# A change to a kernel

A Trainium2 kernel in raw Bass. Each change is traced through the code before it is run; then its result is given, and at the end why.

## The inputs

From the reference program:

~~~python
kernel_name = 'mk_adj_resnorm_d4_adj_r2_eb3fc4'
~~~

The reference program's inputs, by name, type and shape:

~~~text
x: float32 [64, 128, 128]
adj: float32 [128, 128]
L0_gnn_W1: float32 [256, 128]
L0_gnn_b1: float32 [256]
L0_gnn_g1: float32 [256]
L0_gnn_be1: float32 [256]
L0_gnn_W2: float32 [128, 256]
L0_gnn_b2: float32 [128]
L0_gnn_g2: float32 [128]
L0_gnn_be2: float32 [128]
L1_gnn_W1: float32 [128, 128]
L1_gnn_b1: float32 [128]
L1_gnn_W2: float32 [128, 128]
L1_gnn_b2: float32 [128]
L2_gnn_W_lin: float32 [128, 128]
L2_gnn_W_val: float32 [128, 128]
L2_gnn_a: float32 [4, 32]
L2_gnn_W_out: float32 [128, 128]
L2_gnn_src: int32 [256]
L2_gnn_dst: int32 [256]
L3_gnn_Wg0: float32 [128, 128]
L3_gnn_bg0: float32 [128]
L3_gnn_Wg1: float32 [128, 128]
L3_gnn_bg1: float32 [128]
L3_gnn_Wih: float32 [4, 512, 128]
L3_gnn_Whh: float32 [4, 512, 128]
L3_gnn_bih: float32 [4, 512]
L3_gnn_bhh: float32 [4, 512]
~~~

## The kernel

This version passes the check below. Parts that the changes do not touch are left out, as marked.

~~~python
from contextlib import ExitStack
import numpy as np
import concourse.bass as bass
from concourse import mybir
F32 = mybir.dt.float32
I32 = mybir.dt.int32
ALU = mybir.AluOpType
ACT = mybir.ActivationFunctionType
AX = mybir.AxisListType
P = 128
B = 64
TB = 4
TW = TB * P
PAIRS = B // TB // 2
E = 256
EC = E // P
HEADS = 4
DH = P // HEADS
HID = 256
EPS = 1e-5
SKIPS = 4
GATES = 4
HALF = P // 2
SPLITS = (P // 8 - 1, P // 4 - 1, P // 2 - 1)
SWEEPS = 16
POLISHED = (9, 11, 13, 15)
STEPS_BEFORE = 32
SHIFT = 0.9
NORM = 0.5
ROOT1, ROOT2, ROOT3, ROOT4 = -0.4969282, 0.34260187, -0.1923232, 0.05388586
SPREAD = 1e25
FLOOR = 1e-12
TINY = 1e-30
A_AGG, A_COPY, A_HID, A_STATS = 0, 1, 2, 3
BN_ONE, B_RELU, B_OUT, B_KEEP, B_STATS = 19, 22, 23, 24, 25
BN_TWO, C_STAGE, C_TURN, C_ADD, C_SCALE, C_WRITE = 40, 43, 44, 45, 47, 48
TILES = 2 * PAIRS
AT_TURNED, AT_PRODUCTS, AT_LEVEL, AT_Q = (1, 11), (2, 12), (3, 13), (8, 19)
AT_REMOVED, AT_ROW, AT_SPREAD, AT_SIGN, AT_BACK = 9, 10, 20, 21, 22
BIG = 1e30
CREDIT = 3
DEFLATED = 5e-6
WB_W1, WB_W2, WB_LIN, WB_VAL, WB_OUT, WB_ADJ, WB_IH, WB_HH = 0, 2, 4, 5, 6, 7, 8, 24
WBLOCKS = 40
VR_B1, VR_G1, VR_BE1, VR_B2, VR_G2, VR_BE2, VR_L1B1, VR_A, VR_BIH, VR_BHH = 0, 2, 4, 6, 7, 8, 9, 10, 11, 27
VROWS = 43
C_ID, C_ID15, C_SIDE, C_TAIL, C_IOTA, C_PROBE, C_IDX, C_UP, C_LOW = 0, 128, 256, 384, 512, 768, 769, 770, 834
CCOLS = 898
# ... lines 49 to 63 left out
def steps_of(turn):
    if turn < STEPS_BEFORE // 4:
        return list(range(4 * turn, 4 * turn + 4)) + [None]
    if turn == STEPS_BEFORE // 4:
        return [None] * 5
    first = STEPS_BEFORE + sum(5 if t in POLISHED else 4 for t in range(STEPS_BEFORE // 4 + 1, turn))
    return [first + n for n in range(4)] + [first + 4 if turn in POLISHED else None]
# ... lines 71 to 90 left out
def graph_layers(nc, a, out):
    with ExitStack() as ctx:
        def sb(name, shape, dt=F32):
            return ctx.enter_context(nc.sbuf_tensor(name, shape, dt))
        def sem(name):
            return ctx.enter_context(nc.semaphore(name))
        x = sb("x", [P, B, P])
        hid_t = [sb(f"hid_t{k}", [P, B, P]) for k in range(2)]
        feat_t = sb("feat_t", [P, B, P])
        w_nat = hid_t[0]
        w_t = sb("w_t", [P, WBLOCKS, P])
        con = sb("con", [P, CCOLS])
        v_rows = sb("v_rows", [VROWS, P])
        v_cols = sb("v_cols", [P, VROWS])
# ... lines 105 to 116 left out
        xs, at, ht, ms, ys = [[sb(f"{n}{u}", [P, TB, P]) for u in range(2)] for n in ("xs", "at", "ht", "ms", "ys")]
# ... lines 118 to 170 left out
        BATCHES = {2: 8, 3: 8, 4: 16}
        bank = [ctx.enter_context(nc.psum_tensor(f"bank{k}", [P, TW], F32)) for k in range(8)]
        pa, ph, pm, py = bank[0:2], bank[2:4], bank[4:6], bank[6:8]
# ... lines 174 to 181 left out
        l0_in, l0_mid = bank[2:4], (bank[4], bank[7])
# ... lines 183 to 238 left out
        def _(pe):
# ... lines 240 to 299 left out
            def l0_aggregate(n):
# ... lines 301 to 303 left out
                if n > 1:
                    pe.wait_ge(s["l0_agg_sb"], n - 1)
                for b in range(TB):
                    t = mm(l0_in[n % 2][:, b * P:(b + 1) * P], x[:, n * TB + b, :], ahat_t[:, :], start=True, stop=True)
                t.then_inc(s["l0_agg"], 1)
            def l0_hidden(n):
                pe.wait_ge(s["l0_agg_sb"], n + 1)
                for k in range(2):
                    if n:
                        pe.wait_ge(s["l0_hid_sb"], 2 * n + k - 1)
                    mm(l0_mid[k][:, :], w_t[:, WB_W1 + k, :], at[n % 2][:, :, :], start=True, stop=True).then_inc(s["l0_hid"], 1)
            def l0_out(n):
                pe.wait_ge(s["l0_relu"], 2 * n + 2)
                if n > 1:
                    pe.wait_ge(s["l0_out_sb"], n - 1)
                mm(l0_in[n % 2][:, :], w_t[:, WB_W2, :], ht[n % 2][:, :, :], start=True, stop=False)
                mm(l0_in[n % 2][:, :], w_t[:, WB_W2 + 1, :], ms[n % 2][:, :, :], start=False, stop=True).then_inc(s["l0_out"], 1)
            def l0_turned(n):
                pe.wait_ge(s["l0_norm"], n + 1)
# ... lines 323 to 325 left out
                    t = tr(l0_in[n % 2][:, b * P:(b + 1) * P], xs[n % 2][:, b, :], ident)
                t.then_inc(s["l0_turned"], 1)
            def beside(slot):
                if 0 <= slot - A_HID < TILES:
                    l0_hidden(slot - A_HID)
                if 0 <= slot - A_AGG < TILES:
                    l0_aggregate(slot - A_AGG)
                if 0 <= slot - B_OUT < TILES:
                    l0_out(slot - B_OUT)
                if 0 <= slot - C_TURN < TILES:
                    l0_turned(slot - C_TURN)
            def pe_w(i):
                pe.wait_ge(s["j_v_sb"], i + 1)
                pe.wait_ge(s["j_vt_sb"], i + 1)
                mm(j_w, lap[:, :], v_nat, start=True, stop=True).then_inc(s["j_w"], 1)
            def pe_off(i):
                pe.wait_ge(s["j_w_sb"], i + 1)
                mm(j_off, v_nat, jw_sb, start=True, stop=False)
                mm(j_off, jw_sb, v_nat, start=False, stop=True).then_inc(s["j_off"], 1)
                pe.wait_ge(s["j_vw"], i + 1)
                mm(j_drow, ones[:, :], jvw, start=True, stop=True)
                mm(j_dcol, jvw, ones[:, 0:1], start=True, stop=True).then_inc(s["j_d"], 1)
            def pe_turn(i):
                pe.wait_ge(s["j_b"], i + 1)
                tr(j_bt, jb, ident).then_inc(s["j_bt"], 1)
            def pe_y(i):
                pe.wait_ge(s["j_x"], i + 1)
                mm(j_y, jx, jx, start=True, stop=True).then_inc(s["j_y"], 1)
                mm(j_v1, ident, v_t, start=True, stop=False)
                mm(j_v1, jx, v_t, start=False, stop=True).then_inc(s["j_v1"], 1)
            def pe_y2(i):
                pe.wait_ge(s["j_y_sb"], i + 1)
                mm(j_y2, jy_sb, jy_sb, start=True, stop=True)
                mm(j_y2_dve, jy_sb, jy_sb, start=True, stop=True).then_inc(s["j_y2"], 1)
            def pe_f(i):
                pe.wait_ge(s["j_y2_sb"], i + 1)
                pe.wait_ge(s["j_p1"], i + 1)
                mm(j_f, jy2_sb, jp1, start=True, stop=True).then_inc(s["j_f"], 1)
            def pe_v(i):
                pe.wait_ge(s["j_v1_sb"], i + 1)
                pe.wait_ge(s["j_f_sb"], i + 1)
                mm(j_v, jv1_sb, jf_sb, start=True, stop=True).then_inc(s["j_v"], 1)
                mm(j_vt, jf_sb, jv1_sb, start=True, stop=True).then_inc(s["j_vt"], 1)
            def pe_gram(i):
                pe.wait_ge(s["j_m"], 3 * POLISHED.index(i) + 2)
                mm(j_vv, v_nat, v_nat, start=True, stop=True).then_inc(s["j_vv"], 1)
            def pe_polish(i):
                pe.wait_ge(s["j_m"], 3 * POLISHED.index(i) + 3)
                mm(j_v, v_t, jm, start=True, stop=True).then_inc(s["j_v"], 1)
                mm(j_vt, jm, v_t, start=True, stop=True).then_inc(s["j_vt"], 1)
            def pe_rows(h):
                if h is None or h == HALF - 1:
                    return
                k = h + 1
                pe.wait_ge(s["h_col"], h + 1)
                pe.wait_ge(s["h_copied"], h + 1)
                if h == STEPS_BEFORE:
                    pe.wait_ge(s["h_c"], h + 1)
                mm(h_a[:, k:P], ident[:, k:k + 1], a_sb[:, k:P], start=True, stop=True).then_inc(s["h_a"], 1)
                mm(h_y[:, k:P], c_col, a_sb[:, k:P], start=True, stop=True).then_inc(s["h_rows"], 1)
            def pe_rank(h):
                if h is None or h in (STEPS_BEFORE - 1, HALF - 1):
                    return
                k = h + 1
                pv = vp_row[h % 4][:, 1, :]
                pe.wait_ge(s["h_a_row"], h + 1)
                mm(h_mat[:, k:P], ident, a_sb[:, k:P], start=True, stop=False)
                pe.wait_ge(s["h_w"], h + 1)
                mm(h_mat[:, k:P], pv, w_row[:, k:P], start=False, stop=False)
                mm(h_mat[:, k:P], w_row, pv[:, k:P], start=False, stop=True).then_inc(s["h_rank"], 1)
# ... lines 396 to 404 left out
            def pe_solve(n, done, level, levels):
                pe.wait_ge(s["basis_n_sb"], done + level + 1)
                if level:
                    pe.wait_ge(s["basis_z_sb"], done + level)
                z = solved[0:n, :] if level else kept[0:n, 1, :]
                nn, nt = wy_n[0:n, 0:n], wy_n[0:n, HALF:HALF + n]
                t = mm(k_big[0:n, :], nt, z, start=True, stop=True)
                if level < levels - 1:
                    mm(k_n[0:n, 0:n], nt, nn, start=True, stop=True)
                    t = mm(k_nt[0:n, 0:n], nn, nt, start=True, stop=True)
                t.then_inc(s["basis_pe"], 1)
            def pe_basis(n, done):
                pe.wait_ge(s["basis_z_sb"], done)
                mm(k_big, kept[0:n, 0, :], solved[0:n, :], start=True, stop=True).then_inc(s["basis_pe"], 1)
# ... lines 419 to 432 left out
            def jacobi_turn(i):
                h0, h1, h2, h3, h4 = steps_of(i)
                pe_rows(h0)
                pe_w(i)
                beside(4 * i)
                pe_rank(h0)
                pe_off(i)
                pe_rows(h1)
                beside(4 * i + 1)
                pe_rank(h1)
                pe_rows(h2)
                pe_turn(i)
                beside(4 * i + 2)
                pe_rank(h2)
                pe_y(i)
                pe_rows(h3)
                pe_y2(i)
                beside(4 * i + 3)
                pe_f(i)
                pe_rank(h3)
                pe_v(i)
                if i in POLISHED:
                    pe_rows(h4)
                    pe_gram(i)
                    pe_rank(h4)
                    pe_polish(i)
            def removal_turn(i):
                n = STEPS_BEFORE
                pe_w(i)
                beside(4 * i)
                pe_kept_turned(n, 0)
                pe_off(i)
                pe_kept_products(n, 0)
                pe_solve(n, 0, 0, 5)
                beside(4 * i + 1)
                pe_solve(n, 0, 1, 5)
                pe_turn(i)
                pe_solve(n, 0, 2, 5)
                beside(4 * i + 2)
                pe_y(i)
                pe_solve(n, 0, 3, 5)
                pe_y2(i)
                pe_solve(n, 0, 4, 5)
                pe_f(i)
                pe_basis(n, 5)
                pe_v(i)
                beside(4 * i + 3)
                pe_removal()
                pe_new_row()
            def eigenvectors():
                pe.wait_ge(s["eig_start"], 1)
                for i in range(SWEEPS):
                    if i == STEPS_BEFORE // 4:
                        removal_turn(i)
                    else:
                        jacobi_turn(i)
                pe_kept_turned(HALF, 1)
                pe_kept_products(HALF, 1)
                for level in range(6):
                    pe_solve(HALF, 5, level, 6)
                pe_basis(HALF, 11)
                pe.wait_ge(s["e_signs"], 3)
                mm(pa[0][:, 0:3], ones[0:1, :], hs[0:1, 18:21], start=True, stop=True).then_inc(s["basis_pe"], 1)
# ... lines 496 to 677 left out
        def _(act):
# ... lines 679 to 711 left out
            def stager(name, used, size):
                def stage(j):
                    for u in range(2):
                        if not isinstance(j, int) or j:
                            act.wait_ge(s[used], 2 * j + u - 1)
                        f(xs[u][:, 0:size, :], x[:, bass.ds((2 * j + u) * size, size), :], ACT.Copy).then_inc(s[name], 1)
                return stage
            def roots(nb, tile):
# ... lines 720 to 732 left out
                weights_stored()
                act.wait_ge(s["log_in"], 1)
                f(log_a[:, :], sc[:, 10:12], ACT.Ln).then_inc(s["log_done"], 1)
            def l0_hidden(n):
                if n == 0:
                    act.wait_ge(s["cols_stored"], 1)
                for k in range(2):
                    act.wait_ge(s["l0_hid"], 2 * n + k + 1)
                    f(hid_t[k][:, n * TB:(n + 1) * TB, :], l0_mid[k][:, :], ACT.Identity,
                      bias=v_cols[:, VR_B1 + k:VR_B1 + k + 1]).then_inc(s["l0_hid_sb"], 1)
            def l0_root(k):
                act.wait_ge(s["bn_var"], k + 1)
                f(sc[:, 27 + k:28 + k], sc[:, 27 + k:28 + k], ACT.Sqrt).then_inc(s["bn_std"], 1)
            def l0_relu(n):
                act.wait_ge(s["bn_ready"], 1)
                if n > 1:
                    act.wait_ge(s["l0_out"], n - 1)
                for k in range(2):
                    f((ht if k == 0 else ms)[n % 2][:, :, :], hid_t[k][:, n * TB:(n + 1) * TB, :], ACT.Relu,
                      bias=bn[:, 2 * k + 1:2 * k + 2], scale=bn[:, 2 * k:2 * k + 1]).then_inc(s["l0_relu"], 1)
            def l0_norm(n):
                act.wait_ge(s["bn_ready"], 2)
                if n > 1:
                    act.wait_ge(s["l0_turned"], n - 1)
                f(xs[n % 2][:, :, :], feat_t[:, n * TB:(n + 1) * TB, :], ACT.Identity,
                  bias=bn[:, 5:6], scale=bn[:, 4:5]).then_inc(s["l0_norm"], 1)
            def l0_deviation(n):
                act.wait_ge(s["ln_var"], n + 1)
                f(l0_rs[:, n % 4, :], l0_rs[:, n % 4, :], ACT.Sqrt).then_inc(s["ln_std"], 1)
            def l0_written(n):
                act.wait_ge(s["ln_scale"], n + 1)
                for b in range(TB):
                    t = f(x[:, n * TB + b, :], l0_sum[n % 4][:, b, :], ACT.Identity,
                          scale=l0_rs[:, n % 4, b:b + 1], bias=l0_shift[:, n % 4, b:b + 1])
                t.then_inc(s["x_ready"], 1)
            def beside(slot):
                if 0 <= slot - A_HID - 1 < TILES:
                    l0_hidden(slot - A_HID - 1)
                if slot == BN_ONE + 1:
                    l0_root(0)
                    l0_root(1)
                if slot == BN_TWO + 1:
                    l0_root(2)
                if 0 <= slot - C_WRITE < TILES:
                    l0_written(slot - C_WRITE)
                if 0 <= slot - C_ADD - 1 < TILES:
                    l0_deviation(slot - C_ADD - 1)
                if 0 <= slot - B_RELU < TILES:
                    l0_relu(slot - B_RELU)
                if 0 <= slot - C_STAGE < TILES:
                    l0_norm(slot - C_STAGE)
            def act_w(i):
                act.wait_ge(s["j_w"], i + 1)
                f(jw_sb, j_w, ACT.Copy).then_inc(s["j_w_sb"], 1)
            def act_off(i):
                act.wait_ge(s["j_off"], i + 1)
                f(josq, j_off, ACT.Square).then_inc(s["j_osq"], 1)
            def act_dif(i):
                act.wait_ge(s["j_dif"], i + 1)
                f(jdsq, jdif, ACT.Square).then_inc(s["j_dsq"], 1)
                f(jsign, jdif, ACT.Sign, scale=SPREAD)
                f(jabs, jdif, ACT.Abs).then_inc(s["j_sign"], 1)
            def act_hyp(i):
                act.wait_ge(s["j_sum"], i + 1)
                f(jhyp, jhyp, ACT.Sqrt).then_inc(s["j_hyp"], 1)
            def act_row_norm(i):
                act.wait_ge(s["j_t"], i + 1)
                link(f(jsign, jt, ACT.Square, accum_out=js[:, 0:1]))
                link(f(js[:, 2:3], js[:, 0:1], ACT.Sqrt, scale=1.0 / NORM ** 2))
                f(js[:, 3:4], js[:, 2:3], ACT.Sqrt).then_inc(s["j_root"], 1)
            def act_y(i):
                act.wait_ge(s["j_y"], i + 1)
                act.wait_ge(s["j_v1"], i + 1)
                f(jy_sb, j_y, ACT.Copy).then_inc(s["j_y_sb"], 1)
            def act_y2(i):
                act.wait_ge(s["j_y2"], i + 1)
                f(jy2_sb, j_y2, ACT.Copy).then_inc(s["j_y2_sb"], 1)
                f(jv1_sb, j_v1, ACT.Copy).then_inc(s["j_v1_sb"], 1)
            def act_vt(i, polished):
                before = sum(t < i for t in POLISHED)
                act.wait_ge(s["j_vt"], i + before + polished + 1)
                t = f(v_t, j_vt, ACT.Copy)
                if polished or i not in POLISHED:
                    t.then_inc(s["j_vt_sb"], 1)
                else:
                    t.then_inc(s["j_m"], 1)
            def act_vector(h):
                if h is None or h >= HALF:
                    return
                lead = vp_row[h % 4][:, 0, h + 1:h + 2]
                act.wait_ge(s["h_c"], h + 1)
                link(f(scalar(h, LEAD2), lead, ACT.Square, scale=2.0))
                act.wait_ge(s["h_sum"], h + 1)
                f(scalar(h, NORM2), scalar(h, SUM), ACT.Sqrt, scale=4.0, bias=scalar(h, LEAD2)).then_inc(s["h_norm"], 1)
            def act_matrix(h):
                if h is None or h >= HALF - 1 or h == STEPS_BEFORE - 1:
                    return
                k = h + 2
                act.wait_ge(s["h_rank"], h + 1)
                f(c_col, h_mat[:, h + 1:h + 2], ACT.Copy, scale=con[:, C_TAIL + h:C_TAIL + h + 1]).then_inc(s["h_col"], 1)
                f(a_sb[:, k:P], h_mat[:, k:P], ACT.Copy).then_inc(s["h_copied"], 1)
            def act_row(h):
                if h is None or h == HALF - 1:
                    return
                k = h + 1
                act.wait_ge(s["h_a"], h + 1)
                f(a_row[h % 2][:, k:P], h_a[:, k:P], ACT.Copy).then_inc(s["h_a_row"], 1)
            def act_step(h):
                if h is None:
                    return
                act_matrix(h)
                if h != STEPS_BEFORE - 1:
                    act_vector(h + 1)
            def act_kept_turned(call):
                act.wait_ge(s["basis_pe"], AT_TURNED[call])
                f(wy_t, k_big, ACT.Copy).then_inc(s["basis_turned_sb"], 1)
            def act_solve(n, call, level):
                act.wait_ge(s["basis_pe"], AT_LEVEL[call] + level)
                link(f(wy_n[0:n, 0:n], k_n[0:n, 0:n], ACT.Copy))
                f(wy_n[0:n, HALF:HALF + n], k_nt[0:n, 0:n], ACT.Copy).then_inc(s["basis_n_sb"], 1)
            def jacobi_turn(i):
                h0, h1, h2, h3, h4 = steps_of(i)
                act_row(h0)
                act_w(i)
                beside(4 * i)
                act_step(h0)
                act_off(i)
                act_dif(i)
                act_row(h1)
                act_hyp(i)
                beside(4 * i + 1)
                if h1 is not None:
                    act_matrix(h1)
                act_row_norm(i)
                if h1 is not None:
                    act_vector(h1 + 1)
                act_row(h2)
                beside(4 * i + 2)
                act_matrix(h2)
                act_y(i)
                if h2 is not None:
                    act_vector(h2 + 1)
                act_row(h3)
                act_y2(i)
                beside(4 * i + 3)
                act_step(h3)
                act_vt(i, 0)
                if i in POLISHED:
                    act_row(h4)
                    act_step(h4)
                    act_vt(i, 1)
            def removal_turn(i):
                n = STEPS_BEFORE
                act_w(i)
                beside(4 * i)
                act_kept_turned(0)
                act_off(i)
                act_dif(i)
                act_hyp(i)
                act_solve(n, 0, 0)
                beside(4 * i + 1)
                act_row_norm(i)
                act_solve(n, 0, 1)
                act_solve(n, 0, 2)
                act_y(i)
                beside(4 * i + 2)
                act_solve(n, 0, 3)
                act_y2(i)
                act_vt(i, 0)
                beside(4 * i + 3)
                act.wait_ge(s["basis_pe"], AT_REMOVED)
                f(c_col, h_mat[:, n:n + 1], ACT.Copy, scale=con[:, C_TAIL + n - 1:C_TAIL + n]).then_inc(s["h_col"], 1)
                f(a_sb[:, n + 1:P], h_mat[:, n + 1:P], ACT.Copy).then_inc(s["h_copied"], 1)
                act_vector(n)
            def eigenvectors():
                link.flat()
                act.wait_ge(s["eig_start"], 1)
                f(v_t, ident, ACT.Copy).then_inc(s["j_vt_sb"], 1)
                act_vector(0)
                for i in range(SWEEPS):
                    if i == STEPS_BEFORE // 4:
                        removal_turn(i)
                    else:
                        jacobi_turn(i)
                act_kept_turned(1)
                for level in range(5):
                    act_solve(HALF, 1, level)
            def layer1():
                def fetched(j):
                    for u in range(2):
                        act.wait_ge(s["l1_agg"], 2 * j + u + 1)
                        f(at[u][:, :, :], pa[u][:, :], ACT.Copy).then_inc(s["l1_agg_sb"], 1)
                def work(j, fetch):
                    for u in range(2):
                        act.wait_ge(s["l1_hid"], 2 * j + u + 1)
                        f(ht[u][:, :, :], ph[u][:, :], ACT.Relu, bias=v_cols[:, VR_L1B1:VR_L1B1 + 1]).then_inc(s["l1_hid_sb"], 1)
                    fetch()
                behind(PAIRS, fetched, work, lambda j: roots(TB, 16 + 2 * j))
# ... lines 931 to 1060 left out
        def _(dve):
# ... lines 1062 to 1112 left out
            def graph_matrices():
                DEG, DG, DINV, DHAT, RS_, POS = [sc[:, k:k + 1] for k in (0, 1, 2, 3, 8, 4)]
# ... lines 1115 to 1138 left out
            def edges():
# ... lines 1140 to 1146 left out
                for c in range(EC):
                    SRC, KEY, RANK = s_col[:, c:c + 1], rank[:, 0, c:c + 1], rank[:, 1, c:c + 1]
# ... lines 1149 to 1180 left out
                dve.sem_inc(s["log_in"], 1)
                dve.wait_ge(s["edge_adj"], 2)
                copy(rowsum_t[:, :], py[0][0:1, 0:P]).then_inc(s["rowsum_ready"], 1)
            def l0_copy(n):
                dve.wait_ge(s["l0_agg"], n + 1)
                if n > 1:
                    dve.wait_ge(s["l0_hid"], 2 * n - 2)
                copy(at[n % 2][:, :, :], l0_in[n % 2][:, :]).then_inc(s["l0_agg_sb"], 1)
            def l0_stats(n):
                dve.wait_ge(s["l0_hid_sb"], 2 * n + 2)
                for k in range(2):
                    dve.bn_stats(st[:, k, n, :], hid_t[k][:, n * TB:(n + 1) * TB, :])
            def l0_moments(k, half):
                mean_var, std = sc[:, 12 + 2 * half:14 + 2 * half], sc[:, 27 + k:28 + k]
                link(dve.bn_aggr(mean_var, st[:, half, :, :].rearrange("p a b -> p (a b)")))
                ts(std, mean_var[:, 1:2], EPS, None, ALU.add).then_inc(s["bn_var"], 1)
            def l0_factors(k, half, col, g, be):
                mean, std = sc[:, 12 + 2 * half:13 + 2 * half], sc[:, 27 + k:28 + k]
                dve.wait_ge(s["bn_std"], k + 1)
                link(dve.reciprocal(std, std))
                link(tt(bn[:, col:col + 1], std, v_cols[:, g:g + 1], ALU.mult))
                link(tt(sc[:, 30:31], mean, bn[:, col:col + 1], ALU.mult))
                link(tt(bn[:, col + 1:col + 2], v_cols[:, be:be + 1], sc[:, 30:31], ALU.subtract))
            def l0_kept(n):
                dve.wait_ge(s["l0_out"], n + 1)
                ts(feat_t[:, n * TB:(n + 1) * TB, :], l0_in[n % 2][:, :].rearrange("p (a b) -> p a b", a=TB),
                   v_cols[:, VR_B2:VR_B2 + 1], None, ALU.add).then_inc(s["l0_out_sb"], 1)
            def l0_kept_stats(n):
                dve.wait_ge(s["l0_out_sb"], n + 1)
                dve.bn_stats(st[:, 0, n, :], feat_t[:, n * TB:(n + 1) * TB, :])
            def l0_added(n):
# ... lines 1212 to 1214 left out
                y, part_ = l0_sum[n % 4], st[:, n % 2, 4 * (n // 2 % 2):4 * (n // 2 % 2) + 4, :]
                tt(y[:, :, :], x[:, n * TB:(n + 1) * TB, :], l0_in[n % 2][:, :].rearrange("p (a b) -> p a b", a=TB), ALU.add)                    .then_inc(s["l0_added"], 1)
                dve.wait_ge(s["l0_added"], n + 1)
                for b in range(TB):
# ... lines 1219 to 1227 left out
                link(dve.reciprocal(l0_rs[:, n % 4, :], l0_rs[:, n % 4, :]))
                stt(l0_shift[:, n % 4, :], l0_mv[:, n % 4, :, 0], -1.0, l0_rs[:, n % 4, :], ALU.mult, ALU.mult)                    .then_inc(s["ln_scale"], 1)
            def beside(slot):
                if 0 <= slot - A_COPY < TILES:
                    l0_copy(slot - A_COPY)
                if 0 <= slot - A_STATS - 1 < TILES:
                    l0_stats(slot - A_STATS - 1)
                if slot == BN_ONE + 1:
                    link(dve.memset(sc[:, 20:21], 0.0))
                    l0_moments(0, 0)
                    l0_moments(1, 1)
                if slot == BN_ONE + 2:
                    l0_factors(0, 0, 0, VR_G1, VR_BE1)
                    l0_factors(1, 1, 2, VR_G1 + 1, VR_BE1 + 1)
                    dve.sem_inc(s["bn_ready"], 1)
                if 0 <= slot - B_KEEP < TILES:
                    l0_kept(slot - B_KEEP)
                if 0 <= slot - B_STATS < TILES:
                    l0_kept_stats(slot - B_STATS)
                if slot == BN_TWO + 1:
                    link(dve.memset(sc[:, 20:21], 0.0))
                    l0_moments(2, 0)
                if slot == BN_TWO + 2:
                    l0_factors(2, 0, 4, VR_G2, VR_BE2)
                    dve.sem_inc(s["bn_ready"], 1)
                if 0 <= slot - C_SCALE < TILES:
                    l0_scale(slot - C_SCALE)
                if 0 <= slot - C_ADD < TILES:
                    l0_added(slot - C_ADD)
            COL = lambda k: hs[:, k:k + 1]
            KEEP = sc[:, 21:22]
            def dve_dif(i):
                dve.wait_ge(s["j_d"], i + 1)
                stt(jdif, j_drow, j_dcol, con[:, C_SIDE:C_SIDE + P], ALU.subtract, ALU.add).then_inc(s["j_dif"], 1)
            def dve_sum(i):
                dve.wait_ge(s["j_osq"], i + 1)
                dve.wait_ge(s["j_dsq"], i + 1)
                stt(jhyp, jdsq, FLOOR, josq, ALU.add, ALU.add).then_inc(s["j_sum"], 1)
                dve.wait_ge(s["j_sign"], i + 1)
                link.mark(tt(jos, j_off, jsign, ALU.mult))
            def dve_tangents(i):
                dve.wait_ge(s["j_hyp"], i + 1)
                link(tt(jt, jabs, jhyp, ALU.add))
                link(dve.reciprocal(jhyp, jt))
                tt(jt, jos, jhyp, ALU.mult).then_inc(s["j_t"], 1)
            def dve_rows_scaled(i):
                dve.wait_ge(s["j_root"], i + 1)
                link(ts(js[:, 1:2], js[:, 3:4], 1.0, None, ALU.max))
                link(dve.reciprocal(js[:, 4:5], js[:, 1:2]))
                ts(jb, jt, js[:, 4:5], None, ALU.mult).then_inc(s["j_b"], 1)
            def dve_x(i):
                dve.wait_ge(s["j_bt"], i + 1)
                ts(jx, j_bt, js[:, 4:5], -1.0, ALU.mult, ALU.mult).then_inc(s["j_x"], 1)
            def dve_base(i):
                dve.wait_ge(s["j_y_sb"], i + 1)
                link.mark(stt(jb0, jy_sb, ROOT1, ident, ALU.mult, ALU.add))
            def dve_quartic(i):
                dve.wait_ge(s["j_y2"], i + 1)
                stt(jp1, j_y2_dve, ROOT4 / ROOT3, jy_sb, ALU.mult, ALU.add).then_inc(s["j_p1"], 1)
                dve.wait_ge(s["j_y2_sb"], i + 1)
                link.settle()
                link(stt(jb0, jy2_sb, ROOT2, jb0, ALU.mult, ALU.add))
            def dve_f(i):
                dve.wait_ge(s["j_f"], i + 1)
                stt(jf_sb, j_f, ROOT3, jb0, ALU.mult, ALU.add).then_inc(s["j_f_sb"], 1)
            def dve_v(i, polished):
                before = sum(t < i for t in POLISHED)
                dve.wait_ge(s["j_v"], i + before + polished + 1)
                t = copy(v_nat, j_v)
                if polished or i not in POLISHED:
                    t.then_inc(s["j_v_sb"], 1)
                else:
                    t.then_inc(s["j_m"], 1)
            def dve_half(i):
                dve.wait_ge(s["j_vv"], POLISHED.index(i) + 1)
                stt(jm, j_vv, -0.5, con[:, C_ID15:C_ID15 + P], ALU.mult, ALU.add).then_inc(s["j_m"], 1)
            def dve_reflected(h):
                if h is None:
                    return
                k = h + 1
                vp = vp_row[h % 4]
                v, pv = vp[:, 0, :], vp[:, 1, :]
                if h < HALF - 1:
                    dve.wait_ge(s["h_rows"], h + 1)
                    dve.wait_ge(s["h_a_row"], h + 1)
                    dve.wait_ge(s["h_sigma"], h + 1)
                    link(stt(z_row[:, k:P], a_row[h % 2][:, k:P], scalar(h, SIGMA), h_y[:, k:P], ALU.mult, ALU.add))
                dve.wait_ge(s["h_half"], h + 1)
                link(dve.reciprocal(scalar(h, INV), scalar(h, HALFSQ)))
                ts(pv[:, k:P], v[:, k:P], scalar(h, INV), None, ALU.mult).then_inc(s["h_pv"], 1)
                if h == HALF - 1:
                    return
                dve.wait_ge(s["h_pv"], h + 1)
                link(dve.tensor_tensor_reduce(e_vec[:, k:P], pv[:, k:P], z_row[:, k:P], 0.5, 0.0, ALU.mult, ALU.add,
                                              hs[0:1, 16:17]))
                stt(w_row[:, k:P], v[:, k:P], hs[0:1, 16:17], z_row[:, k:P], ALU.mult, ALU.subtract).then_inc(s["h_w"], 1)
                dve.wait_ge(s["h_w"], h + 1)
                if h == STEPS_BEFORE - 1:
                    return
                stt(e_vec[:, k + 1:P], w_row[:, k + 1:P], pv[:, k:k + 1], a_row[h % 2][:, k + 1:P], ALU.mult, ALU.add)\
                    .then_inc(s["h_read"], 1)
            def dve_next(h):
                if h is None or h in (STEPS_BEFORE - 1, HALF - 1):
                    return
                k = h + 1
                pv, c_next = vp_row[h % 4][:, 1, :], vp_row[(h + 1) % 4][:, 0, :]
                dve.wait_ge(s["h_read"], h + 1 if h < STEPS_BEFORE else h)
                if h >= 3:
                    dve.wait_ge(s[f"h_kept{(h + 1) % 4}"], 16 * ((h + 1) // 4))
                stt(c_next[:, k + 1:P], pv[:, k + 1:P], w_row[:, k:k + 1], e_vec[:, k + 1:P], ALU.mult, ALU.add)\
                    .then_inc(s["h_c"], 1)
                squares(h + 1)
            def squares(h):
                dve.wait_ge(s["h_c"], h + 1)
                c = vp_row[h % 4][:, 0, h + 2:P]
                dve.tensor_tensor_reduce(e_vec[:, h + 2:P], c, c, 1.0, 0.0, ALU.mult, ALU.add, scalar(h, SUM))\
                    .then_inc(s["h_sum"], 1)
            def dve_kept_products(n, call):
                dve.wait_ge(s["basis_pe"], AT_PRODUCTS[call])
                link(tt(wy_n[0:n, 0:n], k_n[0:n, 0:n], con[0:n, C_UP:C_UP + n], ALU.mult))
                tt(wy_n[0:n, HALF:HALF + n], k_nt[0:n, 0:n], con[0:n, C_LOW:C_LOW + n], ALU.mult).then_inc(s["basis_n_sb"], 1)
            def dve_solve(n, call, level):
                dve.wait_ge(s["basis_pe"], AT_LEVEL[call] + level)
                z = solved[0:n, :] if level else kept[0:n, 1, :]
                tt(solved[0:n, :], k_big[0:n, :], z, ALU.add).then_inc(s["basis_z_sb"], 1)
                dve.wait_ge(s["basis_z_sb"], 5 * call + level + 1)
            def dve_isolated():
                dve.wait_ge(s["basis_pe"], AT_Q[0])
                link(tt(isolated_q[:, :], k_big, ident, ALU.subtract))
                link(ts(isolated_s[:, :], isolated_q[:, :], iso_back, None, ALU.mult))
                ts(isolated_q[:, :], isolated_q[:, :], iso, None, ALU.mult).then_inc(s["basis_iso"], 1)
            def dve_new_row():
                h = STEPS_BEFORE
                dve.wait_ge(s["basis_pe"], AT_ROW)
                dve.wait_ge(s[f"h_kept{h % 4}"], 16 * (h // 4))
                copy(vp_row[h % 4][:, 0, h + 1:P], k_row[:, h + 1:P]).then_inc(s["h_c"], 1)
                squares(h)
            def jacobi_turn(i):
                h0, h1, h2, h3, h4 = steps_of(i)
                dve_reflected(h0)
                dve_next(h0)
                dve_dif(i)
                beside(4 * i)
                dve_sum(i)
                dve_reflected(h1)
                dve_tangents(i)
                dve_next(h1)
                beside(4 * i + 1)
                dve_rows_scaled(i)
                dve_reflected(h2)
                dve_x(i)
                dve_next(h2)
                beside(4 * i + 2)
                dve_base(i)
                dve_quartic(i)
                dve_reflected(h3)
                dve_f(i)
                dve_next(h3)
                beside(4 * i + 3)
                dve_v(i, 0)
                if i in POLISHED:
                    dve_reflected(h4)
                    dve_half(i)
                    dve_next(h4)
                    dve_v(i, 1)
            def removal_turn(i):
                n = STEPS_BEFORE
                dve_dif(i)
                beside(4 * i)
                dve_kept_products(n, 0)
                dve_sum(i)
                dve_tangents(i)
                dve_solve(n, 0, 0)
                beside(4 * i + 1)
                dve_solve(n, 0, 1)
                dve_rows_scaled(i)
                dve_solve(n, 0, 2)
                dve_x(i)
                beside(4 * i + 2)
                dve_base(i)
                dve_solve(n, 0, 3)
                dve_quartic(i)
                dve_solve(n, 0, 4)
                dve_f(i)
                dve_isolated()
                dve_v(i, 0)
                beside(4 * i + 3)
                dve_new_row()
            def eigenvectors():
                link(ts(tmp[:, 0:P], lap[:, :], 0.0, None, ALU.not_equal))
                link(dve.tensor_reduce(KEEP, tmp[:, 0:P], AX.X, ALU.add))
                link(ts(iso, KEEP, 0.0, None, ALU.is_equal))
                link(ts(iso_shift, iso, SHIFT, None, ALU.mult))
                link(ts(iso_back, iso, -SHIFT, None, ALU.mult))
                link(stt(a_sb[:, :], ident, iso_shift, lap[:, :], ALU.mult, ALU.add))
                link(copy(v_nat, ident))
                for k in range(4):
                    link(dve.memset(vp_row[k], 0.0))
                link(dve.memset(w_row, 0.0))
                link(dve.memset(kept[:, :, :], 0.0))
                link(tt(COL(22), con[:, C_TAIL:C_TAIL + 1], ident[:, 1:2], ALU.add))
                copy(vp_row[0][:, 0, 1:P], a_sb[0:1, 1:P]).then_inc(s["h_c"], 1)
                dve.sem_inc(s["eig_start"], 1)
                dve.sem_inc(s["j_v_sb"], 1)
                dve.sem_inc(s["h_copied"], 1)
                squares(0)
                tt(c_col, a_sb[:, 0:1], COL(22), ALU.mult).then_inc(s["h_col"], 1)
                for i in range(SWEEPS):
                    if i == STEPS_BEFORE // 4:
                        removal_turn(i)
                    else:
                        jacobi_turn(i)
                dve_kept_products(HALF, 1)
                for level in range(6):
                    dve_solve(HALF, 1, level)
                dve.wait_ge(s["basis_pe"], AT_Q[1])
                for k, m in enumerate(SPLITS):
                    link(tt(q_cols[:, 2 * k:2 * k + 2], ident[:, m:m + 2], k_big[:, m:m + 2], ALU.subtract))
                link(copy(q_cols[:, 6:7], con[:, C_PROBE:C_PROBE + 1]))
                dve.wait_ge(s["basis_pe"], AT_SPREAD)
                link(ts(sc[:, 16:19], pa[0][:, 0:3], 0.0, 2.0, ALU.is_ge, ALU.mult))
                link(ts(sc[:, 16:19], sc[:, 16:19], 1.0, None, ALU.subtract))
                dve.wait_ge(s["j_v_sb"], SWEEPS + 1)
                dve.wait_ge(s["j_vt_sb"], SWEEPS + 1)
                dve.sem_inc(s["signs_dve"], 1)
# ... lines 1453 to 1629 left out
_INS = ["x", "adj", "L0_gnn_W1", "L0_gnn_b1", "L0_gnn_g1", "L0_gnn_be1", "L0_gnn_W2", "L0_gnn_b2", "L0_gnn_g2",
# ... lines 1631 to 1633 left out
def kernel(**inputs):
# ... lines 1635 to 1642 left out
    for name, value in given.items():
        v = _np.ascontiguousarray(value)
        arrays[f"in_{name}"] = v
        args[name] = nc.dram_tensor(f"in_{name}", v.shape, _mybir.dt.from_np(v.dtype), kind="ExternalInput").ap()
    out = nc.dram_tensor("out_0", (B, P, P), F32, kind="ExternalOutput").ap()
# ... lines 1648 to 1651 left out
~~~

## The check

Each version is built for the chip and then run in the instruction-level simulator with its race detector on. The run must end, and the outputs must be finite and agree with the reference within bounds. A version can fail by a data race, a semaphore race, a deadlock, NaN or inf, wrong values, a read of memory that it has not written, or a refusal by the build. The simulator fills memory that was never written with NaN and refuses most reads of bytes that still belong to an earlier tile. The race detector takes semaphore waits and drains, with what follows from them, as order. Queue order serves between TensorE's matmuls and transposes, except in the row-tile case below; on another engine it does not order a compute instruction's write after an earlier compute instruction's read, whatever the distance. It also counts as data races, when nothing orders them, two engines on one PSUM bank and 32-partition quadrant, reads included; two matmuls from different row tiles of one tiling mode into one bank and quadrant; and two Pool instructions in which different Q7 cores both read or both write the same 16 partitions, the cores being counted from each operand's start partition. A wait on an engine's compute instruction covers its earlier compute instructions. Most reads of SBUF or PSUM bytes last written under another tensor's name are refused, padding included.

## Change 1, to the kernel above

~~~diff
--- before.py
+++ after.py
@@ -31,9 +31,9 @@
 SPREAD = 1e25
 FLOOR = 1e-12
 TINY = 1e-30
-A_AGG, A_COPY, A_HID, A_STATS = 0, 1, 2, 3
-BN_ONE, B_RELU, B_OUT, B_KEEP, B_STATS = 19, 22, 23, 24, 25
-BN_TWO, C_STAGE, C_TURN, C_ADD, C_SCALE, C_WRITE = 40, 43, 44, 45, 47, 48
+A_AGG, A_COPY, A_HID0, A_HID1, A_SAVE0, A_SAVE1, A_STATS = 0, 1, 1, 2, 2, 3, 4
+BN_ONE, B_RELU, B_OUT, B_KEEP, B_STATS = 20, 22, 23, 24, 25
+BN_TWO, C_STAGE, C_TURN, C_ADD, C_ROOT, C_SCALE, C_WRITE = 41, 43, 44, 45, 46, 47, 48
 TILES = 2 * PAIRS
 AT_TURNED, AT_PRODUCTS, AT_LEVEL, AT_Q = (1, 11), (2, 12), (3, 13), (8, 19)
 AT_REMOVED, AT_ROW, AT_SPREAD, AT_SIGN, AT_BACK = 9, 10, 20, 21, 22
@@ -306,12 +306,11 @@
                 for b in range(TB):
                     t = mm(l0_in[n % 2][:, b * P:(b + 1) * P], x[:, n * TB + b, :], ahat_t[:, :], start=True, stop=True)
                 t.then_inc(s["l0_agg"], 1)
-            def l0_hidden(n):
+            def l0_hidden(n, k):
                 pe.wait_ge(s["l0_agg_sb"], n + 1)
-                for k in range(2):
-                    if n:
-                        pe.wait_ge(s["l0_hid_sb"], 2 * n + k - 1)
-                    mm(l0_mid[k][:, :], w_t[:, WB_W1 + k, :], at[n % 2][:, :, :], start=True, stop=True).then_inc(s["l0_hid"], 1)
+                if n:
+                    pe.wait_ge(s["l0_hid_sb"], 2 * n + k - 1)
+                mm(l0_mid[k][:, :], w_t[:, WB_W1 + k, :], at[n % 2][:, :, :], start=True, stop=True).then_inc(s["l0_hid"], 1)
             def l0_out(n):
                 pe.wait_ge(s["l0_relu"], 2 * n + 2)
                 if n > 1:
@@ -326,14 +325,21 @@
                     t = tr(l0_in[n % 2][:, b * P:(b + 1) * P], xs[n % 2][:, b, :], ident)
                 t.then_inc(s["l0_turned"], 1)
             def beside(slot):
-                if 0 <= slot - A_HID < TILES:
-                    l0_hidden(slot - A_HID)
+                if slot is None:
+                    return
+                if 0 <= slot - A_HID1 < TILES:
+                    l0_hidden(slot - A_HID1, 1)
                 if 0 <= slot - A_AGG < TILES:
                     l0_aggregate(slot - A_AGG)
                 if 0 <= slot - B_OUT < TILES:
                     l0_out(slot - B_OUT)
                 if 0 <= slot - C_TURN < TILES:
                     l0_turned(slot - C_TURN)
+            def behind_rank(slot):
+                if slot is None:
+                    return
+                if 0 <= slot - A_HID0 < TILES:
+                    l0_hidden(slot - A_HID0, 0)
             def pe_w(i):
                 pe.wait_ge(s["j_v_sb"], i + 1)
                 pe.wait_ge(s["j_vt_sb"], i + 1)
@@ -342,6 +348,7 @@
                 pe.wait_ge(s["j_w_sb"], i + 1)
                 mm(j_off, v_nat, jw_sb, start=True, stop=False)
                 mm(j_off, jw_sb, v_nat, start=False, stop=True).then_inc(s["j_off"], 1)
+            def pe_diagonals(i):
                 pe.wait_ge(s["j_vw"], i + 1)
                 mm(j_drow, ones[:, :], jvw, start=True, stop=True)
                 mm(j_dcol, jvw, ones[:, 0:1], start=True, stop=True).then_inc(s["j_d"], 1)
@@ -434,51 +441,55 @@
                 h0, h1, h2, h3, h4 = steps_of(i)
                 pe_rows(h0)
                 pe_w(i)
-                beside(4 * i)
+                beside(h0)
+                pe_off(i)
                 pe_rank(h0)
-                pe_off(i)
+                pe_diagonals(i)
+                behind_rank(h0)
                 pe_rows(h1)
-                beside(4 * i + 1)
+                beside(h1)
                 pe_rank(h1)
+                behind_rank(h1)
                 pe_rows(h2)
                 pe_turn(i)
-                beside(4 * i + 2)
+                beside(h2)
                 pe_rank(h2)
                 pe_y(i)
+                behind_rank(h2)
                 pe_rows(h3)
                 pe_y2(i)
-                beside(4 * i + 3)
+                beside(h3)
                 pe_f(i)
                 pe_rank(h3)
                 pe_v(i)
+                behind_rank(h3)
                 if i in POLISHED:
                     pe_rows(h4)
+                    beside(h4)
                     pe_gram(i)
                     pe_rank(h4)
                     pe_polish(i)
+                    behind_rank(h4)
             def removal_turn(i):
                 n = STEPS_BEFORE
                 pe_w(i)
-                beside(4 * i)
                 pe_kept_turned(n, 0)
                 pe_off(i)
                 pe_kept_products(n, 0)
+                pe_diagonals(i)
                 pe_solve(n, 0, 0, 5)
-                beside(4 * i + 1)
                 pe_solve(n, 0, 1, 5)
+                pe_solve(n, 0, 2, 5)
                 pe_turn(i)
-                pe_solve(n, 0, 2, 5)
-                beside(4 * i + 2)
+                pe_solve(n, 0, 3, 5)
                 pe_y(i)
-                pe_solve(n, 0, 3, 5)
+                pe_solve(n, 0, 4, 5)
                 pe_y2(i)
-                pe_solve(n, 0, 4, 5)
+                pe_basis(n, 5)
                 pe_f(i)
-                pe_basis(n, 5)
-                pe_v(i)
-                beside(4 * i + 3)
                 pe_removal()
                 pe_new_row()
+                pe_v(i)
             def eigenvectors():
                 pe.wait_ge(s["eig_start"], 1)
                 for i in range(SWEEPS):
@@ -733,13 +744,17 @@
                 weights_stored()
                 act.wait_ge(s["log_in"], 1)
                 f(log_a[:, :], sc[:, 10:12], ACT.Ln).then_inc(s["log_done"], 1)
-            def l0_hidden(n):
+            def l0_copy(n):
+                act.wait_ge(s["l0_agg"], n + 1)
+                if n > 1:
+                    act.wait_ge(s["l0_hid"], 2 * n - 2)
+                f(at[n % 2][:, :, :], l0_in[n % 2][:, :], ACT.Copy).then_inc(s["l0_agg_sb"], 1)
+            def l0_hidden(n, k):
                 if n == 0:
                     act.wait_ge(s["cols_stored"], 1)
-                for k in range(2):
-                    act.wait_ge(s["l0_hid"], 2 * n + k + 1)
-                    f(hid_t[k][:, n * TB:(n + 1) * TB, :], l0_mid[k][:, :], ACT.Identity,
-                      bias=v_cols[:, VR_B1 + k:VR_B1 + k + 1]).then_inc(s["l0_hid_sb"], 1)
+                act.wait_ge(s["l0_hid"], 2 * n + k + 1)
+                f(hid_t[k][:, n * TB:(n + 1) * TB, :], l0_mid[k][:, :], ACT.Identity,
+                  bias=v_cols[:, VR_B1 + k:VR_B1 + k + 1]).then_inc(s["l0_hid_sb"], 1)
             def l0_root(k):
                 act.wait_ge(s["bn_var"], k + 1)
                 f(sc[:, 27 + k:28 + k], sc[:, 27 + k:28 + k], ACT.Sqrt).then_inc(s["bn_std"], 1)
@@ -750,6 +765,10 @@
                 for k in range(2):
                     f((ht if k == 0 else ms)[n % 2][:, :, :], hid_t[k][:, n * TB:(n + 1) * TB, :], ACT.Relu,
                       bias=bn[:, 2 * k + 1:2 * k + 2], scale=bn[:, 2 * k:2 * k + 1]).then_inc(s["l0_relu"], 1)
+            def l0_kept(n):
+                act.wait_ge(s["l0_out"], n + 1)
+                f(feat_t[:, n * TB:(n + 1) * TB, :], l0_in[n % 2][:, :], ACT.Identity,
+                  bias=v_cols[:, VR_B2:VR_B2 + 1]).then_inc(s["l0_out_sb"], 1)
             def l0_norm(n):
                 act.wait_ge(s["bn_ready"], 2)
                 if n > 1:
@@ -766,17 +785,25 @@
                           scale=l0_rs[:, n % 4, b:b + 1], bias=l0_shift[:, n % 4, b:b + 1])
                 t.then_inc(s["x_ready"], 1)
             def beside(slot):
-                if 0 <= slot - A_HID - 1 < TILES:
-                    l0_hidden(slot - A_HID - 1)
-                if slot == BN_ONE + 1:
+                if slot is None:
+                    return
+                if 0 <= slot - A_SAVE1 < TILES:
+                    l0_hidden(slot - A_SAVE1, 1)
+                if 0 <= slot - A_SAVE0 < TILES:
+                    l0_hidden(slot - A_SAVE0, 0)
+                if 0 <= slot - A_COPY < TILES:
+                    l0_copy(slot - A_COPY)
+                if slot == BN_ONE:
                     l0_root(0)
                     l0_root(1)
-                if slot == BN_TWO + 1:
+                if slot == BN_TWO:
                     l0_root(2)
+                if 0 <= slot - B_KEEP < TILES:
+                    l0_kept(slot - B_KEEP)
                 if 0 <= slot - C_WRITE < TILES:
                     l0_written(slot - C_WRITE)
-                if 0 <= slot - C_ADD - 1 < TILES:
-                    l0_deviation(slot - C_ADD - 1)
+                if 0 <= slot - C_ROOT < TILES:
+                    l0_deviation(slot - C_ROOT)
                 if 0 <= slot - B_RELU < TILES:
                     l0_relu(slot - B_RELU)
                 if 0 <= slot - C_STAGE < TILES:
@@ -854,56 +881,53 @@
                 h0, h1, h2, h3, h4 = steps_of(i)
                 act_row(h0)
                 act_w(i)
-                beside(4 * i)
+                beside(h0)
                 act_step(h0)
                 act_off(i)
                 act_dif(i)
                 act_row(h1)
                 act_hyp(i)
-                beside(4 * i + 1)
+                beside(h1)
                 if h1 is not None:
                     act_matrix(h1)
                 act_row_norm(i)
                 if h1 is not None:
                     act_vector(h1 + 1)
                 act_row(h2)
-                beside(4 * i + 2)
+                beside(h2)
                 act_matrix(h2)
                 act_y(i)
                 if h2 is not None:
                     act_vector(h2 + 1)
                 act_row(h3)
                 act_y2(i)
-                beside(4 * i + 3)
+                beside(h3)
                 act_step(h3)
                 act_vt(i, 0)
                 if i in POLISHED:
                     act_row(h4)
+                    beside(h4)
                     act_step(h4)
                     act_vt(i, 1)
             def removal_turn(i):
                 n = STEPS_BEFORE
                 act_w(i)
-                beside(4 * i)
                 act_kept_turned(0)
                 act_off(i)
                 act_dif(i)
+                act_solve(n, 0, 0)
                 act_hyp(i)
-                act_solve(n, 0, 0)
-                beside(4 * i + 1)
+                act_solve(n, 0, 1)
                 act_row_norm(i)
-                act_solve(n, 0, 1)
                 act_solve(n, 0, 2)
+                act_solve(n, 0, 3)
                 act_y(i)
-                beside(4 * i + 2)
-                act_solve(n, 0, 3)
                 act_y2(i)
-                act_vt(i, 0)
-                beside(4 * i + 3)
                 act.wait_ge(s["basis_pe"], AT_REMOVED)
                 f(c_col, h_mat[:, n:n + 1], ACT.Copy, scale=con[:, C_TAIL + n - 1:C_TAIL + n]).then_inc(s["h_col"], 1)
                 f(a_sb[:, n + 1:P], h_mat[:, n + 1:P], ACT.Copy).then_inc(s["h_copied"], 1)
                 act_vector(n)
+                act_vt(i, 0)
             def eigenvectors():
                 link.flat()
                 act.wait_ge(s["eig_start"], 1)
@@ -1181,11 +1205,6 @@
                 dve.sem_inc(s["log_in"], 1)
                 dve.wait_ge(s["edge_adj"], 2)
                 copy(rowsum_t[:, :], py[0][0:1, 0:P]).then_inc(s["rowsum_ready"], 1)
-            def l0_copy(n):
-                dve.wait_ge(s["l0_agg"], n + 1)
-                if n > 1:
-                    dve.wait_ge(s["l0_hid"], 2 * n - 2)
-                copy(at[n % 2][:, :, :], l0_in[n % 2][:, :]).then_inc(s["l0_agg_sb"], 1)
             def l0_stats(n):
                 dve.wait_ge(s["l0_hid_sb"], 2 * n + 2)
                 for k in range(2):
@@ -1201,10 +1220,6 @@
                 link(tt(bn[:, col:col + 1], std, v_cols[:, g:g + 1], ALU.mult))
                 link(tt(sc[:, 30:31], mean, bn[:, col:col + 1], ALU.mult))
                 link(tt(bn[:, col + 1:col + 2], v_cols[:, be:be + 1], sc[:, 30:31], ALU.subtract))
-            def l0_kept(n):
-                dve.wait_ge(s["l0_out"], n + 1)
-                ts(feat_t[:, n * TB:(n + 1) * TB, :], l0_in[n % 2][:, :].rearrange("p (a b) -> p a b", a=TB),
-                   v_cols[:, VR_B2:VR_B2 + 1], None, ALU.add).then_inc(s["l0_out_sb"], 1)
             def l0_kept_stats(n):
                 dve.wait_ge(s["l0_out_sb"], n + 1)
                 dve.bn_stats(st[:, 0, n, :], feat_t[:, n * TB:(n + 1) * TB, :])
@@ -1228,26 +1243,24 @@
                 link(dve.reciprocal(l0_rs[:, n % 4, :], l0_rs[:, n % 4, :]))
                 stt(l0_shift[:, n % 4, :], l0_mv[:, n % 4, :, 0], -1.0, l0_rs[:, n % 4, :], ALU.mult, ALU.mult)                    .then_inc(s["ln_scale"], 1)
             def beside(slot):
-                if 0 <= slot - A_COPY < TILES:
-                    l0_copy(slot - A_COPY)
-                if 0 <= slot - A_STATS - 1 < TILES:
-                    l0_stats(slot - A_STATS - 1)
-                if slot == BN_ONE + 1:
+                if slot is None:
+                    return
+                if 0 <= slot - A_STATS < TILES:
+                    l0_stats(slot - A_STATS)
+                if slot == BN_ONE:
                     link(dve.memset(sc[:, 20:21], 0.0))
                     l0_moments(0, 0)
                     l0_moments(1, 1)
-                if slot == BN_ONE + 2:
+                if slot == BN_ONE + 1:
                     l0_factors(0, 0, 0, VR_G1, VR_BE1)
                     l0_factors(1, 1, 2, VR_G1 + 1, VR_BE1 + 1)
                     dve.sem_inc(s["bn_ready"], 1)
-                if 0 <= slot - B_KEEP < TILES:
-                    l0_kept(slot - B_KEEP)
                 if 0 <= slot - B_STATS < TILES:
                     l0_kept_stats(slot - B_STATS)
-                if slot == BN_TWO + 1:
+                if slot == BN_TWO:
                     link(dve.memset(sc[:, 20:21], 0.0))
                     l0_moments(2, 0)
-                if slot == BN_TWO + 2:
+                if slot == BN_TWO + 1:
                     l0_factors(2, 0, 4, VR_G2, VR_BE2)
                     dve.sem_inc(s["bn_ready"], 1)
                 if 0 <= slot - C_SCALE < TILES:
@@ -1367,52 +1380,49 @@
                 dve_reflected(h0)
                 dve_next(h0)
                 dve_dif(i)
-                beside(4 * i)
+                beside(h0)
                 dve_sum(i)
                 dve_reflected(h1)
                 dve_tangents(i)
                 dve_next(h1)
-                beside(4 * i + 1)
+                beside(h1)
                 dve_rows_scaled(i)
                 dve_reflected(h2)
                 dve_x(i)
                 dve_next(h2)
-                beside(4 * i + 2)
+                beside(h2)
                 dve_base(i)
                 dve_quartic(i)
                 dve_reflected(h3)
                 dve_f(i)
                 dve_next(h3)
-                beside(4 * i + 3)
+                beside(h3)
                 dve_v(i, 0)
                 if i in POLISHED:
                     dve_reflected(h4)
                     dve_half(i)
                     dve_next(h4)
+                    beside(h4)
                     dve_v(i, 1)
             def removal_turn(i):
                 n = STEPS_BEFORE
+                dve_kept_products(n, 0)
                 dve_dif(i)
-                beside(4 * i)
-                dve_kept_products(n, 0)
+                dve_solve(n, 0, 0)
                 dve_sum(i)
+                dve_solve(n, 0, 1)
                 dve_tangents(i)
-                dve_solve(n, 0, 0)
-                beside(4 * i + 1)
-                dve_solve(n, 0, 1)
+                dve_solve(n, 0, 2)
                 dve_rows_scaled(i)
-                dve_solve(n, 0, 2)
+                dve_solve(n, 0, 3)
                 dve_x(i)
-                beside(4 * i + 2)
+                dve_solve(n, 0, 4)
                 dve_base(i)
-                dve_solve(n, 0, 3)
                 dve_quartic(i)
-                dve_solve(n, 0, 4)
+                dve_isolated()
                 dve_f(i)
-                dve_isolated()
+                dve_new_row()
                 dve_v(i, 0)
-                beside(4 * i + 3)
-                dve_new_row()
             def eigenvectors():
                 link(ts(tmp[:, 0:P], lap[:, :], 0.0, None, ALU.not_equal))
                 link(dve.tensor_reduce(KEEP, tmp[:, 0:P], AX.X, ALU.add))
~~~

### Trace

1. The diff, hunk by hunk.
- Constants: stage slots are renumbered. A_HID splits into HID0/HID1 and SAVE0/SAVE1, stats move to 4, BN_ONE to 20, BN_TWO to 41, and C_ROOT is named.
- PE: `l0_hidden(n, k)` issues one matmul (bank4 or bank7, `l0_hid`). `beside` takes an `h` or None, `behind_rank` is new, and `pe_off` loses `j_drow`/`j_dcol` to `pe_diagonals`. `pe_off` moves ahead of `pe_rank(h0)`.
- PE removal turn: solves are interleaved differently, `pe_basis` precedes `pe_f`, and `pe_v` comes last.
- ACT: takes `l0_copy` (`at`, `l0_agg_sb`) and `l0_kept` (`feat_t`, `l0_out_sb`); `l0_hidden` is split; the removal turn is reordered.
- DVE: loses those two, its slots are renumbered, and its removal turn is reordered.

2. Do the new slots cover all tiles? `steps_of` gives turns 0–7 h=0..31, turn 8 only None, turn 9 32..36, turn 10 37..40, turn 11 41..45, turn 12 46..49, turn 13 50..54, turn 14 55..58, turn 15 59..63. Every value 0..63 occurs once. TILES = 16: the last aggregate is at 15, copy 16, hid1 17, save1 18, stats 19; then BN_ONE 20, relu 22..37, out 23..38, kept 24..39, kept_stats 25..40, BN_TWO 41, norm 43..58, written 48..63. Nothing is dropped. None is returned early by each `beside` and by `behind_rank`.

3. Semaphore counts for the split hidden stage. PE order: slot 1 hid0(0); slot 2 hid1(0), hid0(1); slot 3 hid1(1), hid0(2). So `l0_hid` counts 2n+k+1 as before. ACT order: slot 2 save0(0); slot 3 save1(0), save0(1). `l0_hid_sb` has the same pattern. hid(n,k) waits `2 * n + k - 1`, which is exactly save(n-1,k), the last reader of that bank. Copy(n) waits `l0_hid` 2n-2, that is hid1(n-2), the last reader of `at[n % 2]`.

4. Can PE and ACT block each other? In slot h, PE `beside` runs hid1(h-2), which needs save1(h-3), the first operation of ACT `beside(h)`; that needs hid1(h-3), PE slot h-1. `behind_rank(h)` needs copy(h-1) and save0(h-2), both in ACT `beside(h)`; those need aggregate(h-1) and hid0(h-2), both PE slot h-1.
Before ACT `beside(h)` come `act_row(h)` and `act_w`, `act_hyp`, `act_row_norm` or `act_y2`, whose PE producers precede `beside(h)` on PE. For h1, `act_hyp` needs `j_sum`, which needs `j_d`; `pe_diagonals` precedes `pe_rows(h1)`. Last trip, slot 17: hid1(15) needs save1(14), ACT slot 17. No cycle.

5. Same-slot waits of ACT on DVE. At slot 20, ACT `l0_root(0)` waits for `bn_var`, which DVE gives in its `beside(20)`, after `dve_dif(5)`. That needs `j_d`: `pe_off` needs `j_w_sb` (`act_w`, already past), `pe_rank(20)` needs `h_a_row` (past) and `h_w` (DVE, past), then `j_vw` from unprinted code. The old slot for both was BN_ONE+1 = 20, the same meeting. Slot 41 is now h0 of turn 11, with the same line order as slot 20. Factors at 21 and 42 come one slot later, before relu 22 and norm 43. `l0_deviation` at 46+n follows `l0_added` at 45+n. These waits resolve.

6. The stages moved to ACT. `f(at[...][:, :, :], l0_in[...][:, :], ACT.Copy)` has the shape form of layer1's `f(at[u][:, :, :], pa[u][:, :], ACT.Copy)`, and ScalarE may read PSUM per the Trainium skill's PSUM page. `l0_kept` uses Identity with a `[P,1]` bias, as `l0_hidden` does; `v_cols` is covered by the `cols_stored` wait at n == 0.
Does `l0_norm` read `feat_t` with only ACT queue order? `act.wait_ge(s["bn_ready"], 2)` follows DVE `l0_kept_stats`, which waits for `l0_out_sb` up to 16. The same chain through `bn_ready` 1 and `l0_hid_sb` 32 covers `hid_t` into relu. Banks: out(n) waits kept(n-2), and kept(n-1) reads the other of banks 2 and 3.

7. Removed DVE waits: what else relied on them? DVE next reads `x` in `l0_added`, after `l0_turned` as its place and name indicate (lines 1212–1214 are left out); norm precedes it by `l0_norm`. PE's ordering behind earlier DVE work still comes from `eig_start`. `l0_stats` keeps its own `l0_hid_sb` wait.

8. `pe_off` ahead of `pe_rank(h0)`: can it write `j_off` while DVE reads `h_y` in `dve_reflected(h0)`? The previous order answers on banks: `pe_rows(h1)` waits only for `act_matrix(h0)`, and `act_off`, later on ACT, was then reading `j_off`. That pair was unordered and passed, so `j_off` shares no bank with `h_a` or `h_y`. Likewise `act_matrix(h0)` reading `h_mat` was unordered with `pe_off`, so those banks differ as well. All other DVE PSUM reads are behind the `j_v_sb` wait of `pe_w`.

9. Removal turn, progress. `basis_pe` order: turned 1, products 2, solves 3..7, basis 8, removal 9, row 10, unchanged against `AT_*`. Walk: DVE products → n_sb 1 → PE solve0 (3) → DVE dif (PE diagonals came earlier) → ACT dif, solve0 (n_sb 2) → DVE solve0, sum → PE solve1 (4) → ACT hyp, solve1 → DVE solve1, tangents → ACT row_norm → PE solve2 (5) → DVE solve2, rows_scaled → PE turn; ACT solve2 → PE solve3 (6) → DVE solve3, x → PE y; ACT solve3 (n_sb 5), y → PE solve4 (7), y2 → DVE solve4, base, quartic → PE basis (8), f → DVE isolated, f → PE removal → ACT `c_col` and `a_sb` copies → PE new_row → DVE new row, PE v. `act_vector(32)` waits on `h_c` and `h_sum` from `dve_new_row`, which precedes `dve_v`. No cycle in printed lines; the waits of `pe_kept_turned`, `pe_kept_products`, `pe_removal` and `pe_new_row` are left out.

10. Removal turn, banks newly met together.
- `j_drow` written while DVE reads `k_n`: previously PE products could write `k_n` while `dve_dif` read `j_drow`, so they differ as far as printed waits show.
- solve0 writes `k_big` while `dve_dif` reads: `act_kept_turned` read `k_big` beside the diagonal matmuls before, so they differ.
- ACT solve0 against DVE's `j_off` product: that product follows the `j_sum` increment, so it was unordered with solve0 earlier too.
- `j_bt` beside ACT solve2, `j_y` beside solve3: formerly beside solve1 and solve2 on the same `k_n`.
- `pe_f` beside `dve_isolated`: formerly beside DVE's solve4 read of `k_big`.
- removal's `h_mat` beside `dve_f`: ordinary turns already run `pe_rank(h3)` beside `dve_f`.
- `pe_v`, which comes after ACT's `h_mat` copy: ordinary turns even run `act_step(h3)` beside `pe_v`.
- `pe_v` beside DVE's `k_row` copy: formerly `pe_new_row` could write `k_row` beside `dve_v` reading `j_v`. For `j_vt` and `j_f` against `k_row` the bank table is left out.

11. Same-engine hazards in the moved blocks. `link.mark` on `jos` is followed by solve1's completion wait and the tangents' links before `jos` is read. `dve_base` marks `jb0`, and `link.settle()` precedes its reuse. `wy_n` and `solved` rewrites wait for the `basis_pe` level of their PE reader.

12. Weighing: every count, slot and cross-engine wait printed closes. The riskiest new access is `pe_v` and `pe_new_row` sharing time with DVE's `k_row` and `j_f` reads; the `j_v` half closes by the old overlap with `dve_v`, the rest lies in unprinted lines and shows no fault. The riskiest data move, `l0_kept` into `l0_norm`, is closed by `act.wait_ge(s["bn_ready"], 2)`. The forecast is that the version passes.

Verdict before the run: it passes the check (chance of passing: 84 in 100).

### Result

The version passed the check. It also gave the right result on a Trainium2 chip.

## Why change 1 passed

A near version deadlocked:

~~~text
DeadlockException: Deadlock detected!
simulate(): machine quiescent with 11 timeline(s) still parked — deadlock:
  Core 0: DVE waits for PE, PE waits for DVE.
  The program has branches, so an instruction said to be still to come may never run.
  Core 0: DVE is stuck at I-7034 (TensorTensor, kernel.py:1365): basis_pe (Sem195) is 4 and must be >= 5. PE I-1044 (Matmult, kernel.py:421) would add 1, but comes 4 instructions after I-1039, where PE is stuck; 17 more instructions would add to it.
[cut]
~~~

From that version to this one:

~~~diff
--- before.py
+++ after.py
@@ -480,6 +480,6 @@
                 pe_solve(n, 0, 0, 5)
                 pe_solve(n, 0, 1, 5)
+                pe_solve(n, 0, 2, 5)
                 pe_turn(i)
-                pe_solve(n, 0, 2, 5)
                 pe_solve(n, 0, 3, 5)
                 pe_y(i)
@@ -916,17 +916,17 @@
                 act_off(i)
                 act_dif(i)
+                act_solve(n, 0, 0)
                 act_hyp(i)
-                act_solve(n, 0, 0)
+                act_solve(n, 0, 1)
                 act_row_norm(i)
-                act_solve(n, 0, 1)
                 act_solve(n, 0, 2)
+                act_solve(n, 0, 3)
                 act_y(i)
-                act_solve(n, 0, 3)
                 act_y2(i)
-                act_vt(i, 0)
                 act.wait_ge(s["basis_pe"], AT_REMOVED)
                 f(c_col, h_mat[:, n:n + 1], ACT.Copy, scale=con[:, C_TAIL + n - 1:C_TAIL + n]).then_inc(s["h_col"], 1)
                 f(a_sb[:, n + 1:P], h_mat[:, n + 1:P], ACT.Copy).then_inc(s["h_copied"], 1)
                 act_vector(n)
+                act_vt(i, 0)
             def eigenvectors():
                 link.flat()
~~~

The change could most easily have broken in the removal turn, where three queues interleave the solves with the sweep.

`dve_solve` at level 2 waits `basis_pe` for `AT_LEVEL[call] + level` = 3 + 2 = 5. PE has raised it to 4 after `pe_kept_turned`, products, level 0 and level 1, so only PE's level 2 gives the fifth.

DVE issues `dve_solve(n, 0, 2)` before `dve_rows_scaled(i)`, which raises `j_b`. `pe_turn` waits for that: `pe.wait_ge(s["j_b"], i + 1)`. PE must therefore issue level 2 before the turn, and this version does: `pe_solve(n, 0, 2, 5)` stands directly above `pe_turn(i)`.

The near version had the two the other way round. DVE stuck with "basis_pe (Sem195) is 4 and must be >= 5" fits exactly. PE is stuck at I-1039, likely the transpose of `pe_turn`; the awaited I-1044 comes 4 instructions later. Each engine waits for an increment that stands behind the other's wait.

The deciding rule, from the code and the message: an engine's queue does not go past a wait, so a cross-engine increment must not stand behind a wait that needs its own consumer's later work. The version's pass shows that the printed order has no such cycle.

The trace in hindsight. Step 9 decided it: "PE solve2 (5) → DVE solve2, rows_scaled → PE turn" is the very order that the near version lacked, with the right count of 5.



Steps 8 and 10 infer separate banks from overlaps that the earlier version already had; the bank table is left out. Step 9 rests partly on the unprinted waits of `pe_kept_turned`, `pe_kept_products`, `pe_removal` and `pe_new_row`, and step 7 on unprinted lines of `l0_added`. The simulator pass settles these doubts for the checker, `pe_v` beside the `k_row` copy included. The reported right result on a Trainium2 chip is separate evidence.

To carry over. When work is re-interleaved on several in-order queues, walk every queue with semaphore counts: each increment that an engine awaits must be issued before any producer wait that depends on that engine's later instructions.
